# A change to a kernel

A Trainium2 kernel in raw Bass. Each change is traced through the code before it is run; then its result is given, and at the end why.

## The inputs

From the reference program:

~~~python
kernel_name = 'mk_flamingo_gated_d4_seqx_r8_74ab02'
~~~

The reference program's inputs, by name, type and shape:

~~~text
x: float32 [32, 128, 128]
ctx_2048: float32 [32, 128, 256]
itok_Bx1_68_817: int32 [32, 1]
mask_BxS2_fk1: float32 [32, 128]
mask_BxS2_if0: int32 [32, 128]
g_xattn: float32 [4]
g_ffn: float32 [4]
L0_xattn_W_src: float32 [256, 256]
L0_xattn_b_src: float32 [256]
L0_xattn_W_tgt: float32 [128, 128]
L0_xattn_b_tgt: float32 [128]
L0_xattn_W_out: float32 [128, 256]
L0_xattn_b_out: float32 [128]
L0_ffn_W_gate: float32 [128, 8]
L0_ffn_b_gate: float32 [8]
L0_ffn_W1: float32 [8, 128, 128]
L0_ffn_b1: float32 [8, 128]
L0_ffn_W2: float32 [8, 128, 128]
L0_ffn_b2: float32 [8, 128]
L1_xattn_W_in: float32 [128, 128]
L1_xattn_b_in: float32 [128]
L1_xattn_g_res: float32 [128]
L1_xattn_g_init: float32 [256]
L1_ffn_router_w: float32 [128, 16]
L1_ffn_wg_r: float32 [16, 128, 32]
L1_ffn_wu_r: float32 [16, 128, 32]
L1_ffn_wd_r: float32 [16, 32, 128]
L1_ffn_wg_s: float32 [2, 128, 64]
L1_ffn_wu_s: float32 [2, 128, 64]
L1_ffn_wd_s: float32 [2, 64, 128]
L2_xattn_Wq: float32 [128, 1024]
L2_xattn_Wkv: float32 [256, 2048]
L2_xattn_null_kv: float32 [2, 64]
L2_xattn_Wout: float32 [1024, 128]
L2_xattn_ln_scale: float32 [128]
L2_xattn_ln_bias: float32 [128]
L2_ffn_attention_mask: float32 [4, 1, 512, 512]
L2_ffn_position_ids: int32 [4, 512]
L2_ffn_router_w: float32 [128, 1]
L2_ffn_router_b: float32 [1]
L2_ffn_wq: float32 [128, 128]
L2_ffn_wk: float32 [128, 128]
L2_ffn_wv: float32 [128, 128]
L2_ffn_wo: float32 [128, 128]
L2_ffn_w1: float32 [128, 512]
L2_ffn_w2: float32 [512, 128]
L2_ffn_ln1: float32 [128]
L2_ffn_ln2: float32 [128]
L3_xattn_b: float32 [128]
L3_ffn_W_exp: float32 [128, 512]
L3_ffn_b_exp: float32 [512]
L3_ffn_up_weights: float32 [9, 256, 2, 2]
L3_ffn_up_bias: float32 [512]
L3_ffn_down_weights: float32 [9, 256, 2, 2]
L3_ffn_W_con: float32 [512, 128]
L3_ffn_b_con: float32 [128]
L3_ffn_down_bias: float32 [128]
~~~

## The kernel

This version passes the check below. Parts that the changes do not touch are left out, as marked.

~~~python
from contextlib import ExitStack
import concourse.bass as bass
from concourse import mybir
F32 = mybir.dt.float32
BF16 = mybir.dt.bfloat16
I32 = mybir.dt.int32
U32 = mybir.dt.uint32
ALU = mybir.AluOpType
ACT = mybir.ActivationFunctionType
AX = mybir.AxisListType
P = 128
NB = 32
D = 128
DC = 256
G4 = 4
# ... lines 16 to 22 left out
SEL = 16
KEEP = 15
def done(n):
    return n + BASE
def bc(ap, shape):
    return ap.broadcast_to(shape)
def setup_block(nc, K, A):
    with ExitStack() as c:
        def sb(name, shape, dt=F32):
            return c.enter_context(nc.sbuf_tensor(name, shape, dt))
        def sem(name):
            return c.enter_context(nc.semaphore(name))
# ... lines 35 to 125 left out
def ln_statistics(nc, K, v, chain):
# ... lines 127 to 140 left out
class Attention:
    def __init__(self, nc, c, tag, groups, seqs, first, extra, psum_steps, shared=()):
        self.groups, self.seqs, self.tag = groups, seqs, tag
        self.units = seqs * groups
        self.turns = NB // seqs
        self.sched, self.copies_first = [], []
        for i in range(first, first + self.units):
            steps, others = [], []
            for kind, j in (("T", i), ("S", i + 2), ("V", i - 1)):
                unit = j % self.units
# ... lines 151 to 159 left out
        def sem(name):
            return c.enter_context(nc.semaphore(f"{tag}_{name}"))
        self.scores_ready = sem("scores_ready")
        self.max_ready = sem("max_ready")
        self.shifted = sem("shifted")
        self.exp_ready = sem("exp_ready")
        self.turned = sem("turned")
        self.turned_copied = sem("turned_copied")
        self.summed = sem("summed")
        self.recip_ready = sem("recip_ready")
        self.null_ready = sem("null_ready")
        self.weighed = sem("weighed")
        self.normed = sem("normed")
        self.ln_chain = sem("ln_chain")
        self.rstd_ready = sem("rstd_ready")
        self.centred_ready = sem("centred_ready")
        self.xn_ready = sem("xn_ready")
        self.wait_carried = sem("wait_carried")
        self.x_done = sem("x_done")
        self.j_steps = [(ahead, s) for ahead, s in self.sched if s[0] in psum_steps]
        assert len(self.j_steps) % 2 == 0
        self.j_ready = {s: sem(f"ready_{s}") for s in psum_steps}
        self.copied = {s: sem(f"copied_{s}") for s in psum_steps}
        self.shared = shared
    def run(self, engine, step_of, copies_first=False):
        sched = self.copies_first if copies_first else self.sched
        for ahead, step in sched:
# ... lines 187 to 191 left out
        for ahead, step in sched:
            if not ahead:
                step_of(self.turns - 1, step)
    def unit(self, it, k, g):
        return self.units * it + self.groups * k + g
    def j_index(self, kind, k):
        return [s for _, s in self.j_steps].index((kind, k))
    def j_bank(self, kind, k):
        return self.j_index(kind, k) % 2
# ... lines 201 to 214 left out
        return done((2 if kind in self.shared else 1) * n)
def start_counts(engine, sems):
    for s in sems:
        engine.sem_inc(s, BASE)
class Buffers:
    pass
def attn_buffers(nc, c, tag):
    def sb(name, shape, dt=F32):
        return c.enter_context(nc.sbuf_tensor(f"{tag}_{name}", shape, dt))
    B = Buffers()
    B.shift = sb("shift", [P, 2, 4])
    B.exp = sb("exp", [P, 2, 4, P])
    B.expT = sb("expT", [P, 2, 4, P])
    B.max = sb("max", [P, 2, 4])
    B.rec = sb("rec", [P, 2, 4])
    B.null = sb("null", [P, 4, 4])
    B.sum = sb("sum", [P, 2, 4])
    return B
def pe_turn(nc, K, pe, a, B, it, k, g, ready):
    u = a.unit(it, k, g)
    s = (a.groups * k + g) % 2
    pe.wait_ge(ready, done(u + 1))
    pe.wait_ge(a.turned_copied, done(u - 1))
    for h in range(4):
        m = nc.tensor.transpose(K.T[:, s, h * P:(h + 1) * P], B.exp[:, s, h, :], K.w["ident"][:, :])
    m.then_inc(a.turned, 1)
def pe_values(nc, K, pe, a, B, it, k, g, values, width):
    u = a.unit(it, k, g)
    s = (a.groups * k + g) % 2
    pe.wait_ge(a.turned_copied, done(u + 1))
    pe.wait_ge(a.normed, done(u - 1))
    for h in range(4):
        m = nc.tensor.matmul(K.O[:, s, h * width:(h + 1) * width], B.expT[:, s, h, :], values(h),
                             start=True, stop=True)
    m.then_inc(a.summed, 1)
def dve_shift(nc, K, v, a, B, it, k, g, scale, clamp=False):
    u = a.unit(it, k, g)
    s = (a.groups * k + g) % 2
    scores = K.S[:, s, :].rearrange("p (h k) -> p h k", h=4)
    v.wait_ge(a.scores_ready, done(u + 1))
    v.wait_ge(a.exp_ready, done(u - 1))
    nc.vector.tensor_reduce(B.max[:, s, :], scores, AX.X, ALU.max).then_inc(a.max_ready, 1)
    v.wait_ge(a.max_ready, done(u + 1))
    if clamp:
        nc.vector.tensor_scalar(B.shift[:, s, :], B.max[:, s, :], 0.0, -scale, ALU.max, ALU.mult).then_inc(a.shifted, 1)
    else:
        nc.vector.tensor_scalar(B.shift[:, s, :], B.max[:, s, :], -scale, None, ALU.mult).then_inc(a.shifted, 1)
def act_exp(nc, K, act, a, B, it, k, g, scale, null=False):
    u = a.unit(it, k, g)
    s = (a.groups * k + g) % 2
    act.wait_ge(a.shifted, done(u + 1))
    if null:
        act.wait_ge(a.weighed, done(u - 3))
        nc.scalar.activation(B.null[:, g, :], B.shift[:, s, :], ACT.Exp).then_inc(a.null_ready, 1)
    act.wait_ge(a.turned, done(u - 1))
    for h in range(4):
        sums = {"accum_out": B.sum[:, s, h:h + 1]} if null else {}
        m = nc.scalar.activation(B.exp[:, s, h, :], K.S[:, s, h * P:(h + 1) * P], ACT.Exp, bias=B.shift[:, s, h:h + 1],
                                 scale=scale, **sums)
    m.then_inc(a.exp_ready, 1)
def act_copy_turned(nc, K, act, a, B, it, k, g):
    u = a.unit(it, k, g)
    s = (a.groups * k + g) % 2
    act.wait_ge(a.turned, done(u + 1))
    act.wait_ge(a.summed, done(u - 1))
    nc.scalar.copy(B.expT[:, s, :, :], K.T[:, s, :].rearrange("p (h k) -> p h k", h=4)).then_inc(a.turned_copied, 1)
def dve_norm(nc, K, v, a, B, it, k, g, out, width):
    u = a.unit(it, k, g)
    s = (a.groups * k + g) % 2
    o = K.O[:, s, 0:4 * width].rearrange("p (h w) -> p h w", h=4)
    v.wait_ge(a.summed, done(u + 1))
    nc.vector.reciprocal(B.rec[:, s, :].unsqueeze(2), o[:, :, width - 1:width]).then_inc(a.recip_ready, 1)
    v.wait_ge(a.recip_ready, done(u + 1))
    nc.vector.tensor_tensor(out, o[:, :, 0:width - 1], bc(B.rec[:, s, :].unsqueeze(2), [P, 4, width - 1]),
                            ALU.mult).then_inc(a.normed, 1)
def pool_rstd(nc, K, pool, ln_chain, rstd_ready):
    pool.wait_ge(ln_chain, 7)
    for own in (slice(0, G4), slice(G4, NB)):
        nc.gpsimd.tensor_tensor(K.rstd[:, own], K.var[:, own], K.neg_half[:, own], ALU.pow).then_inc(rstd_ready, 1)
def pool_normalise(nc, K, pool, a, xn, turn, k):
    b = a.seqs * turn + k
    own = bass.ds(b, 1)
    if k == 0:
        seqs = bass.ds(b, a.seqs)
        nc.gpsimd.tensor_tensor(K.rstd[:, seqs], K.var[:, seqs], K.neg_half[:, 0:a.seqs], ALU.pow).then_inc(a.rstd_ready, 1)
    pool.wait_ge(a.copied["x"], done(b - 1))
    pool.sem_inc(a.wait_carried, 1)
    nc.gpsimd.tensor_tensor(xn[:, k % 2, :], K.x[:, b, :], bc(K.mean[:, own], [P, D]), ALU.subtract).then_inc(a.centred_ready, 1)
    if k == 0:
        pool.wait_ge(a.rstd_ready, done(turn + 1))
    pool.wait_ge(a.centred_ready, done(b + 1))
    pool.sem_inc(a.wait_carried, 1)
# ... lines 307 to 492 stand in the diff
        turn(2 * pair + 1, 1, False)
    turn(TURNS4 - 2, 0, False)
    turn(TURNS4 - 1, 1, True)
def normalise4(nc, K, v, it, xn, xn_ready, used):
    v.wait_ge(used, done(it))
    for j in range(G4):
        b = 4 * it + j
        n = nc.vector.tensor_scalar(xn[:, j, :], K.x[:, b, :], K.mean[:, bass.ds(b, 1)], K.rstd[:, bass.ds(b, 1)],
                                    ALU.subtract, ALU.mult)
    n.then_inc(xn_ready, 1)
TOP2_STEPS = 5
def top2_buffers(sb, experts):
    return {"value": sb("top_value", [P, G4, 8]), "index": sb("top_index", [P, G4, 8], U32), "place": sb("top_place", [P, G4, 2]),
            "equal": sb("top_equal", [P, G4, 2, experts]), "chosen": sb("top_chosen", [P, G4, experts])}
def top2(nc, K, v, top, score, experts, at, step, carried):
    v.sem_inc(carried, 1)
    for j in range(G4):
        m = nc.vector.max(top["value"][:, j, :], score[:, j, :])
    m.then_inc(step, 1)
    v.wait_ge(step, at(1))
    v.sem_inc(carried, 1)
    for j in range(G4):
        m = nc.vector.max_index(top["index"][:, j, :], top["value"][:, j, :], score[:, j, :])
    m.then_inc(step, 1)
    v.wait_ge(step, at(2))
    nc.vector.tensor_copy(top["place"][:, :, :], top["index"][:, :, 0:2]).then_inc(step, 1)
    v.wait_ge(step, at(3))
    shape = [P, 2, experts]
    for j in range(G4):
        m = nc.vector.tensor_tensor(top["equal"][:, j, :, :], bc(K.w["iota_row"][:, 0:experts].unsqueeze(1), shape),
                                    bc(top["place"][:, j, :].unsqueeze(2), shape), ALU.is_equal)
    m.then_inc(step, 1)
    v.wait_ge(step, at(4))
    nc.vector.tensor_tensor(top["chosen"][:, :, :], top["equal"][:, :, 0, :], top["equal"][:, :, 1, :], ALU.add).then_inc(step, 1)
    v.wait_ge(step, at(5))
def layer0_ffn(nc, K, A):
    E = EXPERTS0
    with ExitStack() as c:
        def sb(name, shape, dt=F32):
            return c.enter_context(nc.sbuf_tensor(f"f0_{name}", shape, dt))
        def sem(name):
            return c.enter_context(nc.semaphore(f"f0_{name}"))
        xn = sb("xn", [P, G4, D])
        xnT = sb("xnT", [P, 2, G4 * P])
        score = sb("score", [P, G4, E])
        top = top2_buffers(sb, E)
# ... lines 539 to 544 left out
        ln_chain = sem("ln_chain")
        rstd_ready = sem("rstd_ready")
        xn_ready = sem("xn_ready")
# ... lines 548 to 555 left out
        bias_ready = sem("bias_ready")
# ... lines 557 to 563 left out
        with nc.Block() as block:
# ... lines 565 to 569 left out
            def _(pool):
                pool_rstd(nc, K, pool, ln_chain, rstd_ready)
                pool.wait_ge(up_loaded, 16)
                pool.wait_ge(K.w_loaded[7], K.w_count[7])
# ... lines 574 to 582 left out
                        m = nc.tensor.transpose(K.T[:, 0, j * P:(j + 1) * P], xn[:, j, :], K.w["ident"][:, :])
# ... lines 584 to 597 left out
                        m = nc.tensor.transpose(K.J[0:E, 1, j * P:(j + 1) * P], weight[:, s, j, :], K.w["ident"][:, :])
# ... lines 599 to 706 left out
                            nc.vector.tensor_tensor(K.hot[:, :, :], bc(K.w["ident"][:, :].unsqueeze(1), [P, NB, P]),
                                                    bc(K.plug[:, :].unsqueeze(2), [P, NB, P]), ALU.mult)
# ... lines 709 to 718 left out
def butterfly(nc, pool, rows, spare, w, fold, transposed):
    R = rows.shape[1]
    n = 0
    for r in range(R):
        src, dst = rows[:, r, :], spare[:, r, :]
        for stage in (reversed(range(9)) if transposed else range(9)):
# ... lines 725 to 738 left out
            src, dst = dst, src
# ... lines 740 to 743 left out
def layer1_attention(nc, K, A):
# ... lines 745 to 748 left out
    with ExitStack() as c:
        def sb(name, shape, dt=F32):
            return c.enter_context(nc.sbuf_tensor(f"l1_{name}", shape, dt))
        def sem(name):
            return c.enter_context(nc.semaphore(f"l1_{name}"))
# ... lines 754 to 766 left out
        ln_chain = sem("ln_chain")
# ... lines 768 to 774 left out
        turned = sem("turned")
        hT_ready = sem("hT_ready")
        sum_ready = sem("sum_ready")
        x_done = sem("x_done")
        with nc.Block() as block:
# ... lines 780 to 837 left out
            def _(pool):
                start_counts(pool, [scales_ready])
                pool.wait_ge(pre, 9)
                with pool.Fori(0, TURNS4) as it:
                    own = bass.ds(G4 * it, G4)
# ... lines 843 to 855 left out
                def turn(it, s, last):
                    if not last:
                        prepare(it + 1, 1 - s)
# ... lines 859 to 873 left out
                        m = nc.tensor.transpose(K.T[:, s, j * P:(j + 1) * P], hn[:, j, :], K.w["ident"][:, :])
# ... lines 875 to 892 left out
def layer1_ffn(nc, K, A):
    E = EXPERTS1
    CH = 5
    with ExitStack() as c:
        def sb(name, shape, dt=F32):
            return c.enter_context(nc.sbuf_tensor(f"f1_{name}", shape, dt))
        def sem(name):
            return c.enter_context(nc.semaphore(f"f1_{name}"))
        xn = sb("xn", [P, G4, D])
        xnT = sb("xnT", [P, 2, G4 * P])
# ... lines 903 to 905 left out
        top = top2_buffers(sb, E)
# ... lines 907 to 914 left out
        ln_chain = sem("ln_chain")
        rstd_ready = sem("rstd_ready")
        xn_ready = sem("xn_ready")
# ... lines 918 to 922 left out
        exp_ready = sem("exp_ready")
# ... lines 924 to 932 left out
        x_done = sem("x_done")
# ... lines 934 to 937 left out
        with nc.Block() as block:
# ... lines 939 to 956 left out
                        m = nc.tensor.transpose(K.J[:, 0, j * P:(j + 1) * P], xn[:, j, :], K.w["ident"][:, :])
# ... lines 958 to 967 left out
                        m = nc.tensor.transpose(K.J[0:E, 0, j * P:(j + 1) * P], comb[:, j, :], K.w["ident"][:, :])
# ... lines 969 to 1007 left out
            def _(act):
# ... lines 1009 to 1018 left out
                def exp(it):
# ... lines 1020 to 1042 left out
            def _(v):
# ... lines 1044 to 1063 left out
                def step(it, n, ins):
# ... lines 1065 to 1115 left out
def layer2_attention(nc, K, A):
    H, HD, NT = 16, 64, 8
    UNITS = 2 * NB
    HALF = NT // 2
    scale = float(HD) ** -0.5
    with ExitStack() as c:
        def sb(name, shape, dt=F32):
            return c.enter_context(nc.sbuf_tensor(f"l2_{name}", shape, dt))
        def sem(name):
            return c.enter_context(nc.semaphore(f"l2_{name}"))
        ctxT = sb("ctxT", [P, 4, 2, P])
        xn = sb("xn", [P, 2, D])
        xnT = sb("xnT", [P, 2, P])
        qT = sb("qT", [P, 2, NT, P])
        kT = sb("kT", [P, 2, NT, P])
        vals = sb("vals", [P, 2, NT, P])
        exp = sb("exp", [P, 2, NT, P + 1])
        expT = sb("expT", [P, NT, P])
        attnT = sb("attnT", [P, 2, NT, P])
        top = sb("top", [P, 2, NT])
        rec = sb("rec", [P, 2, NT])
        xb = sb("xb", [P, 2, D])
# ... lines 1138 to 1145 left out
        ctx_loaded = [sem(f"ctx_loaded{k}") for k in range(4)]
        prepared = sem("prepared")
        ln_chain = sem("ln_chain")
        rstd_ready = sem("rstd_ready")
        xn_ready = sem("xn_ready")
        x_turned = sem("x_turned")
        xT_copied = sem("xT_copied")
        k_ready = sem("k_ready")
        k_copied = sem("k_copied")
        q_ready = sem("q_ready")
        q_copied = sem("q_copied")
        v_ready = sem("v_ready")
        v_copied = sem("v_copied")
        scores_ready = sem("scores_ready")
        max_ready = sem("max_ready")
        clamped = sem("clamped")
        shifted = sem("shifted")
        exp_ready = sem("exp_ready")
        sum_ready = sem("sum_ready")
        recip_ready = sem("recip_ready")
        weighed = sem("weighed")
        turned = sem("turned")
        turned_copied = sem("turned_copied")
        summed = sem("summed")
        attn_copied = sem("attn_copied")
        o_ready = sem("o_ready")
# ... lines 1172 to 1174 left out
        xb_ready = sem("xb_ready")
        x_done = sem("x_done")
# ... lines 1177 to 1212 left out
                def turn_x(b):
                    pe.wait_ge(xn_ready, b + 1)
                    pe.wait_ge(k_copied, 2 * b + 2)
                    nc.tensor.transpose(K.J[:, 1, 0:P], xn[:, b % 2, :], ident[:, :]).then_inc(x_turned, 1)
# ... lines 1217 to 1236 left out
                def turn(b, i):
                    u = 2 * b + i
                    pe.wait_ge(weighed, u + 1)
                    need(pe, turned_copied, u)
                    for n in range(NT):
                        m = nc.tensor.transpose(K.T[:, n // HALF, (n % HALF) * P:(n % HALF + 1) * P], exp[:, u % 2, n, 0:P], ident[:, :])
                    m.then_inc(turned, 1)
# ... lines 1244 to 1374 left out
                def copy_keys(b, i):
                    act.wait_ge(k_ready, 2 * b + i + 1)
                    nc.scalar.activation(kT[:, b % 2, HALF * i:HALF * i + HALF, :], tiles(K.J[:, i, :]), ACT.Identity,
                                         bias=neg_nullk[:, 0:1]).then_inc(k_copied, 1)
                def copy_x(b):
                    act.wait_ge(x_turned, b + 1)
                    nc.scalar.copy(xnT[:, b % 2, :], K.J[:, 1, 0:P]).then_inc(xT_copied, 1)
                def copy_query(b, i):
                    act.wait_ge(q_ready, 2 * b + i + 1)
                    nc.scalar.copy(qT[:, b % 2, HALF * i:HALF * i + HALF, :], tiles(K.J[:, 1, :])).then_inc(q_copied, 1)
                def exponent(b, i):
                    u = 2 * b + i
                    act.wait_ge(shifted, u + 1)
                    nc.scalar.activation(exp[:, u % 2, :, :], exp[:, u % 2, :, :], ACT.Exp, scale=scale).then_inc(exp_ready, 1)
                def copy_turned(b, i):
                    act.wait_ge(turned, 2 * b + i + 1)
                    nc.scalar.copy(expT[:, :, :], K.T[:, :, :].rearrange("p a (h k) -> p (a h) k", k=P)).then_inc(turned_copied, 1)
# ... lines 1392 to 1425 left out
                def rstd(own):
                    nc.gpsimd.tensor_tensor(K.rstd[:, own], K.var[:, own], K.neg_half[:, own], ALU.pow).then_inc(rstd_ready, 1)
                def normalise(b):
                    pool.wait_ge(rstd_ready, 1 if b < G4 else 2)
                    need(pool, x_turned, b - 1)
                    nc.gpsimd.tensor_scalar(xn[:, b % 2, :], K.x[:, b, :], K.mean[:, b:b + 1], K.rstd[:, b:b + 1],
                                            ALU.subtract, ALU.mult).then_inc(xn_ready, 1)
# ... lines 1433 to 1443 left out
                def residual(b):
                    need(pool, x_done, b - 1)
                    nc.gpsimd.tensor_tensor(xb[:, b % 2, :], K.x[:, b, :], gbias[:, :], ALU.add).then_inc(xb_ready, 1)
# ... lines 1447 to 1464 left out
def layer2_ffn(nc, K, A):
    NG, GB = 4, 8
    H, HD = 16, 8
    W = HD + 1
# ... lines 1469 to 1474 left out
    with ExitStack() as c:
        def sb(name, shape, dt=F32):
            return c.enter_context(nc.sbuf_tensor(f"f2_{name}", shape, dt))
        def sem(name):
            return c.enter_context(nc.semaphore(f"f2_{name}"))
        xn = sb("xn", [P, NB, D])
        big = sb("big", [P, NB, P])
        big2 = sb("big2", [P, NB, P])
        kz = big2[:, :, :].rearrange("p (s h) t -> p s h t", s=2)
# ... lines 1484 to 1487 left out
        top = sb("top", [NB, SEL])
# ... lines 1489 to 1496 left out
        turns = sb("turns", [P, 4, 4])
# ... lines 1498 to 1512 left out
        qT = sb("qT", [P, NG, P])
        kT = sb("kT", [P, NG, P])
        vx = sb("vx", [P, NG, H, W])
# ... lines 1516 to 1521 left out
        ln_chain = sem("ln_chain")
# ... lines 1523 to 1537 left out
        x_done = sem("x_done")
# ... lines 1539 to 1548 left out
        B = attn_buffers(nc, c, "f2a")
# ... lines 1550 to 1570 left out
                nc.tensor.transpose(K.S[0:NB, 0, 0:P], wr[:, :], K.w["ident"][:, :]).then_inc(event["router_turned"], 1)
# ... lines 1572 to 1588 left out
                    nc.tensor.transpose(K.T[:, 0, g * P:(g + 1) * P], xsT[:, g, :], K.w["ident"][:, :])
                for g in range(NG):
                    m = nc.tensor.transpose(K.T[:, 1, g * RC:(g + 1) * RC], tabT[0:RC, g, :], K.w["ident"][0:RC, 0:RC])
# ... lines 1592 to 1604 left out
                    m = nc.tensor.transpose(K.J[:, 0, g * P:(g + 1) * P], rope[:, g, 0:H, :], K.w["ident"][:, :])
                m.then_inc(event["q_turned"], 1)
                for g in range(NG):
                    m = nc.tensor.transpose(K.T[:, 0, g * P:(g + 1) * P], rope[:, g, H:2 * H, :], K.w["ident"][:, :])
# ... lines 1609 to 1625 left out
                    m = nc.tensor.transpose(K.J[:, 0, g * P:(g + 1) * P], attn[:, g, :], K.w["ident"][:, :])
# ... lines 1627 to 1635 left out
                        m = nc.tensor.transpose(K.T[:, t % 2, j * P:(j + 1) * P], big[:, G4 * t + j, :], K.w["ident"][:, :])
# ... lines 1637 to 1639 left out
                    m = nc.tensor.transpose(K.J[:, 0, g * P:(g + 1) * P], sq[:, g, :], K.w["ident"][:, :])
# ... lines 1641 to 1700 left out
                nc.gpsimd.tensor_tensor(K.rstd[:, :], K.var[:, :], K.neg_half[:, :], ALU.pow).then_inc(event["rstd"], 1)
# ... lines 1702 to 1848 left out
def need(engine, sem, n):
    if n > 0:
        engine.wait_ge(sem, n)
def layer3_attention(nc, K, A):
    H, HD = 16, 8
    UNITS = 2 * NB
    C = 32
    with ExitStack() as c:
        def sb(name, shape, dt=F32):
            return c.enter_context(nc.sbuf_tensor(f"l3_{name}", shape, dt))
        def sem(name):
            return c.enter_context(nc.semaphore(f"l3_{name}"))
        kT = sb("kT", [P, 4, P])
        kz = sb("kz", [P, 2, 4, P])
        head4 = sb("head4", [P, 4])
        vx = sb("vx", [P, 2, H, C])
        xn = sb("xn", [P, 2, D])
        qT = sb("qT", [P, 2, P])
        top = sb("top", [P, 2, 8])
        exp = sb("exp", [P, 2, 8, P])
        expT = sb("expT", [P, 2, 8, P])
        sums = sb("sums", [P, 4, P])
        rec = sb("rec", [P, 2, H])
        upd = sb("upd", [P, 2, D])
        ln_chain = sem("ln_chain")
        rstd_ready = sem("rstd_ready")
        keys_loaded = [sem(f"keys_loaded{k}") for k in range(4)]
        constants_set = sem("constants_set")
        keys_ready = sem("keys_ready")
        values_ready = sem("values_ready")
        xn_ready = sem("xn_ready")
        xn_turned = sem("xn_turned")
        query_ready = sem("query_ready")
        scores_ready = sem("scores_ready")
        max_ready = sem("max_ready")
        shifted = sem("shifted")
        exp_ready = sem("exp_ready")
# ... lines 1886 to 1907 left out
                def turn_x(b):
                    pe.wait_ge(xn_ready, b + 1)
                    need(pe, normed, b - 3)
                    nc.tensor.transpose(K.O[:, 1, 0:P], xn[:, b % 2, :], ident[:, :]).then_inc(xn_turned, 1)
# ... lines 1912 to 1926 left out
                def turn(u):
                    pe.wait_ge(exp_ready, u + 1)
                    need(pe, turned_copied, u)
                    for i in range(8):
                        m = nc.tensor.transpose(K.T[:, i // 4, (i % 4) * P:(i % 4 + 1) * P], exp[:, u % 2, i, :], ident[:, :])
                    m.then_inc(turned, 1)
# ... lines 1933 to 1992 left out
                def statistics(b):
                    v.wait_ge(x_done, b + 1)
                    nc.vector.bn_stats(K.st6[:, b, :], K.x[:, b, :])
# ... lines 1996 to 2009 left out
                def copy_query(b):
                    act.wait_ge(xn_turned, b + 1)
                    need(act, scores_ready, 2 * (b - 1))
                    nc.scalar.mul(qT[:, b % 2, :], K.O[:, 1, 0:P], float(HD) ** -0.5).then_inc(query_ready, 1)
                def exponent(u):
                    act.wait_ge(shifted, u + 1)
                    nc.scalar.activation(exp[:, u % 2, :, :], exp[:, u % 2, :, :], ACT.Exp).then_inc(exp_ready, 1)
                def copy_turned(u):
                    act.wait_ge(turned, u + 1)
                    need(act, summed, u - 1)
                    nc.scalar.copy(expT[:, u % 2, :, :], K.T[:, :, :].rearrange("p a (h k) -> p (a h) k", k=P)).then_inc(turned_copied, 1)
# ... lines 2021 to 2039 left out
                def normalise(b):
                    pool.wait_ge(rstd_ready, 1 if b < G4 else 2)
                    need(pool, xn_turned, b - 1)
                    nc.gpsimd.tensor_scalar(xn[:, b % 2, :], K.x[:, b, :], K.mean[:, b:b + 1], K.rstd[:, b:b + 1],
                                            ALU.subtract, ALU.mult).then_inc(xn_ready, 1)
                def keys(b):
                    pool.wait_ge(keys_loaded[b % 4], 16 * (b // 4) + 16)
                    need(pool, scores_ready, 2 * (b - 1))
                    nc.gpsimd.tensor_tensor(kz[:, b % 2, :, :], bc(kT[:, b % 4, :].unsqueeze(1), [P, 4, P]),
                                            bc(head4[:, :].unsqueeze(2), [P, 4, P]), ALU.mult).then_inc(keys_ready, 1)
# ... lines 2050 to 2074 left out
        def sb(name, shape, dt=F32):
            return c.enter_context(nc.sbuf_tensor(f"f3_{name}", shape, dt))
        def sem(name):
            return c.enter_context(nc.semaphore(f"f3_{name}"))
# ... lines 2079 to 2253 left out
def program(nc, A, out):
    with ExitStack() as c:
        def sb(name, shape, dt=F32):
            return c.enter_context(nc.sbuf_tensor(name, shape, dt))
        def ps(name):
            return c.enter_context(nc.psum_tensor(name, [P, 2, 512], F32))
        def sem(name):
            return c.enter_context(nc.semaphore(name))
# ... lines 2262 to 2279 left out
        weights.update({name: early.enter_context(nc.sbuf_tensor("w_" + name, shapes[name], F32)) for name in shapes
# ... lines 2281 to 2389 left out
~~~

## The check

Each version is built for the chip and then run in the instruction-level simulator with its race detector on. The run must end, and the outputs must be finite and agree with the reference within bounds. A version can fail by a data race, a semaphore race, a deadlock, NaN or inf, wrong values, a read of memory that it has not written, or a refusal by the build. The simulator fills memory that was never written with NaN and refuses most reads of bytes that still belong to an earlier tile.

## Change 1, to the kernel above

~~~diff
--- before.py
+++ after.py
@@ -307,186 +307,299 @@
     nc.gpsimd.tensor_tensor(xn[:, k % 2, :], xn[:, k % 2, :], bc(K.rstd[:, own], [P, D]), ALU.mult).then_inc(a.xn_ready, 1)
 def layer0_attention(nc, K, A):
     H, HD = 8, 16
-    W = HD + 1
+    HALF = H // 2
+    C = 32
+    scale = float(HD) ** -0.5
     with ExitStack() as c:
         def sb(name, shape, dt=F32):
             return c.enter_context(nc.sbuf_tensor(f"l0_{name}", shape, dt))
         def sem(name):
             return c.enter_context(nc.semaphore(f"l0_{name}"))
-        extra = (("u", 3), ("v", -1), ("k", -5), ("q", -3), ("o", 4), ("x", -4))
-        a = Attention(nc, c, "l0", 2, 4, 3, extra, ("k", "v", "x", "q", "u", "o"))
-        B = attn_buffers(nc, c, "l0")
         ctxT = sb("ctxT", [P, 4, 2, P])
         mask_bc = sb("mask_bc", [P, NB, P])
-        mask_col = sb("mask_col", [P, NB])
+        neg_rows = sb("neg_rows", [P, NB * P], BF16)
+        head4 = sb("head4", [P, HALF])
+        w_pad = sb("w_pad", [P, 2, D])
+        b_v = sb("b_v", [P, 1])
+        b_v_all = sb("b_v_all", [P, P])
+        gate_bias = sb("gate_bias", [P, D])
         xn = sb("xn", [P, 2, D])
         xnT = sb("xnT", [P, 4, P])
         qT = sb("qT", [P, 2, P])
         kT = sb("kT", [P, 2, P])
-        kz = sb("kz", [P, 2, H, P])
-        vx = sb("vx", [P, 2, H, W])
-        upd = sb("upd", [P, 2, D])
-        updT = sb("updT", [P, 2, D])
+        kz = sb("kz", [P, 2, HALF, P])
+        vx = sb("vx", [P, 3, H, C])
+        top = sb("top", [P, 2, H])
+        exp = sb("exp", [P, 2, H, P])
+        expT = sb("expT", [P, H, P])
+        rec = sb("rec", [P, 2 * P])
+        updT = sb("updT", [P, 2, 2, P])
+        xb = sb("xb", [P, 2, D])
         ctx_loaded = [sem(f"ctx_loaded{k}") for k in range(4)]
-        neg_row = sb("neg_row", [1, NB * P], BF16)
         mask_loaded = sem("mask_loaded")
+        cleared = sem("cleared")
         neg_moved = sem("neg_moved")
+        w_pad_loaded = sem("w_pad_loaded")
+        b_v_loaded = sem("b_v_loaded")
+        constants_set = sem("constants_set")
+        bias_summed = sem("bias_summed")
+        bias_ready = sem("bias_ready")
+        ln_chain = sem("ln_chain")
+        rstd_ready = sem("rstd_ready")
+        xn_ready = sem("xn_ready")
+        x_turned = sem("x_turned")
+        xT_copied = sem("xT_copied")
+        k_ready = sem("k_ready")
+        k_copied = sem("k_copied")
         keys_ready = sem("keys_ready")
-        ones_set = sem("ones_set")
+        v_ready = sem("v_ready")
+        v_copied = sem("v_copied")
+        q_ready = sem("q_ready")
+        q_copied = sem("q_copied")
+        scores_ready = sem("scores_ready")
+        max_ready = sem("max_ready")
+        shifted = sem("shifted")
+        exp_ready = sem("exp_ready")
+        turned = sem("turned")
+        turned_copied = sem("turned_copied")
+        summed = sem("summed")
+        recip_ready = sem("recip_ready")
+        upd_ready = sem("upd_ready")
+        o_ready = sem("o_ready")
+        xb_ready = sem("xb_ready")
+        x_done = sem("x_done")
         with nc.Block() as block:
             @block.sync
             def _(sp):
+                context = A["ctxT"].rearrange("b (c p) t -> p b c t", p=P)
+                def load_context(b):
+                    need(sp, v_ready, b - 3)
+                    sp.dma_start(ctxT[:, b % 4, :, :], context[:, b, :, :]).then_inc(ctx_loaded[b % 4], 16)
+                sp.dma_start(b_v[:, :], A["b_srcv"].rearrange("o p -> p o")).then_inc(b_v_loaded, 16)
+                load_context(0)
                 mv = A["mask_BxS2_fk1"].rearrange("(o b) k -> o b k", o=1)
-                sp.dma_start(mask_bc[:, :, :], bc(mv, [P, NB, P])).then_inc(mask_loaded, 16)
-                sp.dma_start(mask_col[:, :], A["maskT"]).then_inc(mask_loaded, 16)
-                sp.dma_start(neg_row[0:1, :].rearrange("o (b k) -> o b k", b=NB), K.neg32[:, :]).then_inc(neg_moved, 16)
-                context = A["ctxT"].rearrange("b (c p) t -> p b c t", p=P)
+                for i in range(4):
+                    own = slice(8 * i, 8 * i + 8)
+                    sp.dma_start(mask_bc[:, own, :], bc(mv[:, own, :], [P, 8, P])).then_inc(mask_loaded, 16)
+                sp.wait_ge(cleared, 2)
+                for e in range(2):
+                    sp.dma_start(neg_rows[64 * e:64 * e + 1, :].rearrange("o (b k) -> o b k", b=NB), K.neg32[:, :]).then_inc(neg_moved, 16)
+                for h in range(H):
+                    g, j = divmod(h, 4)
+                    sp.dma_start(w_pad[C * j:C * j + HD, g, :], A["w_out0T"][D + HD * h:D + HD * h + HD, :]).then_inc(w_pad_loaded, 16)
                 for turn in range(TURNS4):
                     for b in range(4 * turn, 4 * turn + 4):
-                        sp.wait_ge(a.copied["v"], done(b - 3))
-                        sp.dma_start(ctxT[:, b % 4, :, :], context[:, b, :, :]).then_inc(ctx_loaded[b % 4], 16)
+                        if b > 0:
+                            load_context(b)
                     if turn + 1 < len(WEIGHTS):
                         K.load_weights(sp, turn + 1)
                     own = slice(G4 * turn, G4 * turn + G4)
                     sp.dma_start(K.ctx[:, own, :], A["ctx_2048"].rearrange("b p f -> p b f")[:, own, :]).then_inc(K.ctx_loaded, 16)
             @block.tensor
             def _(pe):
-                start_counts(pe, [a.scores_ready, a.turned, a.summed, *a.j_ready.values()])
+                ident = K.w["ident"]
                 pe.wait_ge(K.w_loaded[0], K.w_count[0])
-                pe.wait_ge(neg_moved, 16)
-                def step_of(it, step):
-                    kind, k = step[0], step[1]
-                    b = 4 * it + k
-                    if kind in a.copied:
-                        a.wait_bank(pe, it, kind, k)
-                        J = K.J[:, a.j_bank(kind, k), 0:P]
-                    if kind == "k":
-                        pe.wait_ge(ctx_loaded[k], 16 * it + 16)
-                        for j in range(2):
-                            m = nc.tensor.matmul(J, K.w["w_src"][:, j, 0:D], ctxT[:, k, j, :], start=(j == 0), stop=(j == 1))
-                    elif kind == "v":
-                        for j in range(2):
-                            nc.tensor.matmul(J, ctxT[:, k, j, :], K.w["w_src"][:, j, D:2 * D], start=(j == 0), stop=False)
-                        m = nc.tensor.matmul(J, K.ones_row[0:1, :], K.w["b_srcv"][0:1, :], start=False, stop=True)
-                    elif kind == "x":
-                        pe.wait_ge(a.xn_ready, done(b + 1))
-                        m = nc.tensor.transpose(J, xn[:, k % 2, :], K.w["ident"][:, :])
-                    elif kind == "q":
-                        pe.wait_ge(a.copied["x"], done(4 * it + k + 1))
-                        m = nc.tensor.matmul(J, K.w["w_tgt"][:, :], xnT[:, k, :], start=True, stop=True)
-                    elif kind == "u":
-                        pe.wait_ge(a.normed, done(a.unit(it, k, 1) + 1))
-                        m = nc.tensor.transpose(J, upd[:, k % 2, :], K.w["ident"][:, :])
-                    elif kind == "o":
-                        pe.wait_ge(a.copied["u"], done(4 * it + k + 1))
-                        nc.tensor.matmul(J, xnT[:, k, :], K.w["w_out0"][:, 0, :], start=True, stop=False)
-                        nc.tensor.matmul(J, K.ones_row[0:1, :], K.w["b_out0"][0:1, :], start=False, stop=False)
-                        m = nc.tensor.matmul(J, updT[:, k % 2, :], K.w["w_out0"][:, 1, :], start=False, stop=True)
-                    elif kind == "S":
-                        g = step[2]
-                        u = a.unit(it, k, g)
-                        s = (2 * k + g) % 2
-                        if g == 0:
-                            pe.wait_ge(a.copied["q"], done(4 * it + k + 1))
-                            pe.wait_ge(keys_ready, done(4 * it + k + 1))
-                        pe.wait_ge(a.exp_ready, done(u - 1))
-                        neg = bc(neg_row[0:1, bass.ds((4 * it + k) * P, P)].unsqueeze(1), [1, 4, P])
-                        nc.tensor.matmul(K.S[:, s, :], qT[:, k % 2, :], kz[:, k % 2, 4 * g:4 * g + 4, :],
-                                         start=True, stop=False)
-                        nc.tensor.matmul(K.S[:, s, :], K.ones_bf[0:1, :], neg, start=False, stop=True)\
-                            .then_inc(a.scores_ready, 1)
-                    elif kind == "T":
-                        pe_turn(nc, K, pe, a, B, it, k, step[2], a.exp_ready)
-                    elif kind == "V":
-                        g = step[2]
-                        if g == 0:
-                            pe.wait_ge(a.copied["v"], done(4 * it + k + 1))
-                        pe_values(nc, K, pe, a, B, it, k, g, lambda h: vx[:, k % 2, 4 * g + h, :], W)
-                    if kind in a.copied:
-                        m.then_inc(a.j_ready[kind], 1)
-                a.run(pe, step_of)
+                def turn_x(b):
+                    pe.wait_ge(xn_ready, b + 1)
+                    need(pe, x_done, b - 3)
+                    nc.tensor.transpose(K.J[:, 0, 0:P], xn[:, b % 2, :], ident[:, :]).then_inc(x_turned, 1)
+                def keys(b):
+                    pe.wait_ge(ctx_loaded[b % 4], 16 * (b // 4) + 16)
+                    need(pe, q_copied, b)
+                    for j in range(2):
+                        m = nc.tensor.matmul(K.J[:, 1, 0:P], K.w["w_src"][:, j, 0:D], ctxT[:, b % 4, j, :], start=(j == 0), stop=(j == 1))
+                    m.then_inc(k_ready, 1)
+                def values(b):
+                    pe.wait_ge(xT_copied, b + 1)
+                    for j in range(2):
+                        m = nc.tensor.matmul(K.J[:, 0, 0:P], ctxT[:, b % 4, j, :], K.w["w_src"][:, j, D:2 * D], start=(j == 0), stop=(j == 1))
+                    m.then_inc(v_ready, 1)
+                def query(b):
+                    pe.wait_ge(xT_copied, b + 1)
+                    pe.wait_ge(k_copied, b + 1)
+                    nc.tensor.matmul(K.J[:, 1, 0:P], K.w["w_tgt"][:, :], xnT[:, b % 4, :], start=True, stop=True).then_inc(q_ready, 1)
+                def score(b):
+                    pe.wait_ge(q_copied, b + 1)
+                    pe.wait_ge(keys_ready, b + 1)
+                    need(pe, shifted, b)
+                    for e in range(2):
+                        own = slice(64 * e, 64 * e + 64)
+                        nc.tensor.matmul(K.S[:, e, :], qT[own, b % 2, :], kz[own, b % 2, :, :], start=True, stop=False)
+                    for e in range(2):
+                        own = slice(64 * e, 64 * e + 64)
+                        neg = bc(neg_rows[own, b * P:(b + 1) * P].unsqueeze(1), [64, HALF, P])
+                        m = nc.tensor.matmul(K.S[:, e, :], K.ones_bf[own, :], neg, start=False, stop=True)
+                    m.then_inc(scores_ready, 1)
+                def turn(b):
+                    pe.wait_ge(exp_ready, b + 1)
+                    need(pe, turned_copied, b)
+                    for h in range(H):
+                        m = nc.tensor.transpose(K.T[:, h // 4, (h % 4) * P:(h % 4 + 1) * P], exp[:, b % 2, h, :], ident[:, :])
+                    m.then_inc(turned, 1)
+                def attend(b):
+                    pe.wait_ge(turned_copied, b + 1)
+                    pe.wait_ge(v_copied, b + 1)
+                    need(pe, upd_ready, b - 1)
+                    for h in range(H):
+                        g, j = divmod(h, 4)
+                        nc.tensor.matmul(K.O[C * j:C * j + C, b % 2, g * P:(g + 1) * P], vx[:, b % 3, h, :], expT[:, h, :],
+                                         start=True, stop=True)
+                    for h in range(H):
+                        g, j = divmod(h, 4)
+                        m = nc.tensor.matmul(K.O[C * j:C * j + C, b % 2, 2 * P + g * P:2 * P + (g + 1) * P], K.ones_f[:, 0:C],
+                                             expT[:, h, :], start=True, stop=True)
+                    m.then_inc(summed, 1)
+                def project(b):
+                    pe.wait_ge(upd_ready, b + 1)
+                    pe.wait_ge(v_copied, min(b + 4, NB))
+                    need(pe, x_done, b)
+                    nc.tensor.matmul(K.J[:, 0, 0:P], xnT[:, b % 4, :], K.w["w_out0"][:, 0, :], start=True, stop=False)
+                    for g in range(2):
+                        m = nc.tensor.matmul(K.J[:, 0, 0:P], updT[:, b % 2, g, :], w_pad[:, g, :], start=False, stop=(g == 1))
+                    m.then_inc(o_ready, 1)
+                pe.wait_ge(constants_set, 3)
+                nc.tensor.matmul(K.O[:, 0, 0:P], b_v_all[:, :], K.w["w_out0"][:, 1, :], start=True, stop=False)
+                nc.tensor.matmul(K.O[:, 0, 0:P], K.ones_row[0:1, :], K.w["b_out0"][0:1, :], start=False, stop=True).then_inc(bias_summed, 1)
+                turn_x(0)
+                keys(0)
+                values(0)
+                query(0)
+                pe.wait_ge(neg_moved, 32)
+                pe.wait_ge(bias_ready, 1)
+                for b in range(NB + 2):
+                    if b < NB:
+                        score(b)
+                    if b + 1 < NB:
+                        turn_x(b + 1)
+                        keys(b + 1)
+                        values(b + 1)
+                    if 0 < b <= NB:
+                        turn(b - 1)
+                    if b + 1 < NB:
+                        query(b + 1)
+                    if b == 2:
+                        pe.wait_ge(w_pad_loaded, 16 * H)
+                    if b > 1:
+                        project(b - 2)
+                    if 0 < b <= NB:
+                        attend(b - 1)
             @block.vector
             def _(v):
-                start_counts(v, [a.max_ready, a.shifted, a.recip_ready, a.normed, a.x_done,
-                                 a.copied["k"], a.copied["q"], a.copied["o"]])
-                nc.vector.memset(vx[:, :, :, HD:W], 1.0).then_inc(ones_set, 1)
-                ln_statistics(nc, K, v, a.ln_chain)
+                nc.vector.memset(neg_rows[:, :], 0.0).then_inc(cleared, 1)
+                nc.vector.memset(w_pad[:, :, :], 0.0).then_inc(cleared, 1)
+                ln_statistics(nc, K, v, ln_chain)
+                nc.vector.memset(vx[:, :, :, HD:C], 0.0).then_inc(constants_set, 1)
                 v.wait_ge(K.w_loaded[0], K.w_count[0])
-                v.wait_ge(mask_loaded, 32)
+                nc.vector.tensor_reduce(head4[:, :], K.w["head16"][:, :].rearrange("p (e l) -> p l e", e=2), AX.X, ALU.add)\
+                    .then_inc(constants_set, 1)
+                v.wait_ge(b_v_loaded, 16)
+                nc.vector.tensor_scalar(b_v_all[:, :], K.ones_f[:, :], b_v[:, 0:1], None, ALU.mult).then_inc(constants_set, 1)
                 v.wait_ge(K.gates_ready, 1)
-                def step_of(it, step):
-                    kind, k = step[0], step[1]
-                    b = 4 * it + k
-                    if kind in ("k", "q"):
-                        v.wait_ge(a.j_ready[kind], done(b + 1))
-                        if kind == "k":
-                            v.wait_ge(keys_ready, done(b - 1))
-                        else:
-                            v.wait_ge(a.scores_ready, done(a.unit(it, k, 1) + 1 - 4))
-                        dst, bias = (kT, K.w["b_srck"]) if kind == "k" else (qT, K.w["b_tgt"])
-                        nc.vector.scalar_tensor_tensor(
-                            out=dst[:, k % 2, :], in0=K.J[:, a.j_bank(kind, k), 0:P], scalar=bias[:, 0:1],
-                            in1=mask_bc[:, b, :], op0=ALU.add, op1=ALU.mult).then_inc(a.copied[kind], 1)
-                    elif kind == "S":
-                        dve_shift(nc, K, v, a, B, it, k, step[2], float(HD) ** -0.5)
-                    elif kind == "V":
-                        g = step[2]
-                        if g == 0:
-                            v.wait_ge(a.copied["u"], done(b - 1))
-                        dve_norm(nc, K, v, a, B, it, k, g,
-                                 upd[:, k % 2, 64 * g:64 * g + 64].rearrange("p (h d) -> p h d", h=4), W)
-                    elif kind == "o":
-                        v.wait_ge(a.j_ready[kind], done(b + 1))
-                        nc.vector.scalar_tensor_tensor(
-                            out=K.x[:, b, :], in0=K.J[:, a.j_bank(kind, k), 0:P], scalar=K.tg[:, 0:1],
-                            in1=K.x[:, b, :], op0=ALU.mult, op1=ALU.add).then_inc(a.copied["o"], 1)
-                        v.wait_ge(a.copied["o"], done(b + 1))
-                        nc.vector.bn_stats(K.st6[:, b, :], K.x[:, b, :])
-                a.run(v, step_of)
+                v.wait_ge(bias_summed, 1)
+                nc.vector.tensor_scalar(gate_bias[:, :], K.O[:, 0, 0:P], K.tg[:, 0:1], None, ALU.mult).then_inc(bias_ready, 1)
+                grid = K.S[:, :, :].rearrange("p a (h k) -> p (a h) k", k=P)
+                def copy_query(b):
+                    if b % 8 == 0:
+                        v.wait_ge(mask_loaded, 16 * (b // 8) + 16)
+                    v.wait_ge(q_ready, b + 1)
+                    nc.vector.scalar_tensor_tensor(out=qT[:, b % 2, :], in0=K.J[:, 1, 0:P], scalar=K.w["b_tgt"][:, 0:1],
+                                                   in1=mask_bc[:, b, :], op0=ALU.add, op1=ALU.mult).then_inc(q_copied, 1)
+                def shift(b):
+                    s = b % 2
+                    v.wait_ge(scores_ready, b + 1)
+                    nc.vector.tensor_reduce(top[:, s, :], grid, AX.X, ALU.max).then_inc(max_ready, 1)
+                    v.wait_ge(max_ready, b + 1)
+                    nc.vector.tensor_tensor(exp[:, s, :, :], grid, bc(top[:, s, :].unsqueeze(2), [P, H, P]), ALU.subtract)\
+                        .then_inc(shifted, 1)
+                def divide(b):
+                    v.wait_ge(summed, b + 1)
+                    nc.vector.reciprocal(rec[:, :], K.O[:, b % 2, 2 * P:4 * P]).then_inc(recip_ready, 1)
+                    v.wait_ge(recip_ready, b + 1)
+                    nc.vector.tensor_tensor(updT[:, b % 2, :, :].rearrange("p g t -> p (g t)"), K.O[:, b % 2, 0:2 * P], rec[:, :], ALU.mult)\
+                        .then_inc(upd_ready, 1)
+                def finish(b):
+                    v.wait_ge(o_ready, b + 1)
+                    v.wait_ge(xb_ready, b + 1)
+                    nc.vector.scalar_tensor_tensor(out=K.x[:, b, :], in0=K.J[:, 0, 0:P], scalar=K.tg[:, 0:1], in1=xb[:, b % 2, :],
+                                                   op0=ALU.mult, op1=ALU.add).then_inc(x_done, 1)
+                def statistics(b):
+                    v.wait_ge(x_done, b + 1)
+                    nc.vector.bn_stats(K.st6[:, b, :], K.x[:, b, :])
+                copy_query(0)
+                for b in range(NB + 2):
+                    if b < NB:
+                        shift(b)
+                    if b + 1 < NB:
+                        copy_query(b + 1)
+                    if b > 1:
+                        finish(b - 2)
+                    if 0 < b <= NB:
+                        divide(b - 1)
+                    if b > 1:
+                        statistics(b - 2)
             @block.scalar
             def _(act):
-                start_counts(act, [a.exp_ready, a.turned_copied, a.copied["x"], a.copied["v"], a.copied["u"]])
-                act.wait_ge(mask_loaded, 32)
-                act.wait_ge(ones_set, 1)
-                def step_of(it, step):
-                    kind, k = step[0], step[1]
-                    b = 4 * it + k
-                    if kind in ("x", "u"):
-                        act.wait_ge(a.j_ready[kind], done(b + 1))
-                        act.wait_ge(a.copied["o"], done(b - 3 if kind == "x" else b - 1))
-                        nc.scalar.copy(xnT[:, k, :] if kind == "x" else updT[:, k % 2, :], K.J[:, a.j_bank(kind, k), 0:P])\
-                            .then_inc(a.copied[kind], 1)
-                    elif kind == "v":
-                        act.wait_ge(a.j_ready[kind], done(b + 1))
-                        act.wait_ge(a.summed, done(a.unit(it, k, 1) + 1 - 4))
-                        nc.scalar.mul(vx[:, k % 2, :, 0:HD], K.J[:, a.j_bank(kind, k), 0:P].rearrange("p (h d) -> p h d", h=H),
-                                      mask_col[:, bass.ds(b, 1)]).then_inc(a.copied["v"], 1)
-                    elif kind == "S":
-                        act_exp(nc, K, act, a, B, it, k, step[2], float(HD) ** -0.5)
-                    elif kind == "T":
-                        act_copy_turned(nc, K, act, a, B, it, k, step[2])
-                a.run(act, step_of, copies_first=True)
+                act.wait_ge(constants_set, 1)
+                def copy_x(b):
+                    act.wait_ge(x_turned, b + 1)
+                    nc.scalar.copy(xnT[:, b % 4, :], K.J[:, 0, 0:P]).then_inc(xT_copied, 1)
+                def copy_keys(b):
+                    act.wait_ge(k_ready, b + 1)
+                    need(act, keys_ready, b - 1)
+                    nc.scalar.activation(kT[:, b % 2, :], K.J[:, 1, 0:P], ACT.Identity, bias=K.w["b_srck"][:, 0:1]).then_inc(k_copied, 1)
+                def copy_values(b):
+                    act.wait_ge(v_ready, b + 1)
+                    nc.scalar.copy(vx[:, b % 3, :, 0:HD], K.J[:, 0, 0:P].rearrange("p (h d) -> p h d", h=H)).then_inc(v_copied, 1)
+                def exponent(b):
+                    act.wait_ge(shifted, b + 1)
+                    nc.scalar.activation(exp[:, b % 2, :, :], exp[:, b % 2, :, :], ACT.Exp, scale=scale).then_inc(exp_ready, 1)
+                def copy_turned(b):
+                    act.wait_ge(turned, b + 1)
+                    nc.scalar.copy(expT[:, :, :], K.T[:, :, :].rearrange("p a (h k) -> p (a h) k", k=P)).then_inc(turned_copied, 1)
+                for b in range(NB + 1):
+                    if b == 0:
+                        copy_x(0)
+                        copy_keys(0)
+                        copy_values(0)
+                    else:
+                        exponent(b - 1)
+                    if b + 1 < NB:
+                        copy_x(b + 1)
+                        copy_keys(b + 1)
+                        copy_values(b + 1)
+                    if b > 0:
+                        copy_turned(b - 1)
             @block.gpsimd
             def _(pool):
-                start_counts(pool, [keys_ready, a.rstd_ready, a.centred_ready, a.xn_ready])
-                pool.wait_ge(a.ln_chain, 7)
-                pool.wait_ge(K.w_loaded[0], K.w_count[0])
-                pool_normalise(nc, K, pool, a, xn, 0, 0)
-                def keys_and_rows(it, k):
-                    b = 4 * it + k
-                    pool.wait_ge(a.copied["k"], done(b + 1))
-                    pool.wait_ge(a.scores_ready, done(2 * b - 2))
-                    nc.gpsimd.tensor_tensor(kz[:, k % 2, :, :], bc(kT[:, k % 2, :].unsqueeze(1), [P, H, P]),
-                                            bc(K.w["head16"][:, :].unsqueeze(2), [P, H, P]), ALU.mult).then_inc(keys_ready, 1)
-                    if k < 3:
-                        pool_normalise(nc, K, pool, a, xn, it, k + 1)
-                    elif not isinstance(it, int):
-                        pool_normalise(nc, K, pool, a, xn, it + 1, 0)
-                with pool.Fori(0, a.turns - 1) as it:
-                    for k in range(4):
-                        keys_and_rows(it, k)
-                for k in range(4):
-                    keys_and_rows(a.turns - 1, k)
+                pool.wait_ge(ln_chain, 7)
+                def rstd(own):
+                    nc.gpsimd.tensor_tensor(K.rstd[:, own], K.var[:, own], K.neg_half[:, own], ALU.pow).then_inc(rstd_ready, 1)
+                def normalise(b):
+                    pool.wait_ge(rstd_ready, 1 if b < G4 else 2)
+                    need(pool, x_turned, b - 1)
+                    nc.gpsimd.tensor_scalar(xn[:, b % 2, :], K.x[:, b, :], K.mean[:, b:b + 1], K.rstd[:, b:b + 1],
+                                            ALU.subtract, ALU.mult).then_inc(xn_ready, 1)
+                def mask_keys(b):
+                    pool.wait_ge(k_copied, b + 1)
+                    need(pool, scores_ready, b - 1)
+                    nc.gpsimd.tensor_tensor(kz[:, b % 2, :, :], bc(kT[:, b % 2, :].unsqueeze(1), [P, HALF, P]),
+                                            bc(head4[:, :].unsqueeze(2), [P, HALF, P]), ALU.mult).then_inc(keys_ready, 1)
+                def residual(b):
+                    need(pool, x_done, b - 1)
+                    nc.gpsimd.tensor_tensor(xb[:, b % 2, :], K.x[:, b, :], gate_bias[:, :], ALU.add).then_inc(xb_ready, 1)
+                rstd(slice(0, G4))
+                normalise(0)
+                normalise(1)
+                pool.wait_ge(constants_set, 2)
+                mask_keys(0)
+                rstd(slice(G4, NB))
+                pool.wait_ge(bias_ready, 1)
+                for b in range(NB):
+                    if b + 1 < NB:
+                        if b > 0:
+                            normalise(b + 1)
+                        mask_keys(b + 1)
+                    residual(b)
 def run_turns(engine, turn):
     with engine.Fori(0, TURNS4 // 2 - 1) as pair:
         turn(2 * pair, 0, False)
~~~

### Trace

1. Inventory of the diff, all inside `layer0_attention`.
 - Sizes: `HALF` = 4 and `C` = 32; the `Attention` schedule and `attn_buffers` go.
 - New SBUF: `neg_rows`, `head4`, `w_pad`, `b_v`, `b_v_all`, `gate_bias`, `top`, `exp`, `expT`, `rec`, `xb`. `vx` has three slots, `updT` has two halves.
 - Sync: context loads are throttled by `v_ready`. The mask arrives as four DMAs on `mask_loaded`; two DMAs raise `neg_moved`, eight raise `w_pad_loaded`.
 - TensorE: `J` bank 0 carries x, values and projection; bank 1 carries keys and query. `S` holds one bank per half, `T` eight transposes, `O` one slot per sequence.
 - VectorE: clears, constants, query copy, shift, division, `finish`, statistics.
 - ScalarE: copies of x, keys and values, then exponent and turned copy.
 - GpSimd: rstd, normalisation, masked keys and residual.

2. Context slots. `load_context(4)` waits `v_ready` 1, so `keys(0)` and `values(0)` have finished reading slot 0. Its semaphore had one earlier DMA, already awaited by `keys(0)` at 16. At b=31 the wait is 28, so slot 3's user 27 is finished. Four semaphores keep each wait to one DMA in flight. Closed.

3. Mask loading. Sync issues four copies back to back, i=0..3, each with `.then_inc(mask_loaded, 16)`, and has no wait between them. The reader is `copy_query`: `if b % 8 == 0: v.wait_ge(mask_loaded, 16 * (b // 8) + 16)`. At b=0 the threshold is 16, at b=8 it is 32, at b=16 it is 48, at b=24 it is 64. Does 16 identify the first piece? Four DMAs can contribute to it, for a possible total of 64.

4. The Trainium skill's DMA page says that a DMA's engines finish independently and that two DMAs in flight on one semaphore let a threshold pass before the earlier one has landed. It also says completion is not FIFO per issuing engine. Thus the wait for 16 at b=0 can be met by increments of pieces 1, 2 or 3, while `mask_bc[:, 0:8, :]` is unfinished. Only the wait for 64 identifies every piece. The removed code issued two mask DMAs and waited for 32, the full total. This is a real ambiguous wait, at the first `copy_query(0)`.

5. Other shared DMA semaphores. `neg_moved` has two DMAs and the reader waits 32. `w_pad_loaded` has eight and the reader waits 128. `b_v_loaded` has one and waits 16. These totals are unambiguous. Both destinations of the first two were memset before: `sp.wait_ge(cleared, 2)` orders them.

6. Constants. VectorE increments `constants_set` from the `vx` padding, `head4`, then `b_v_all`. ScalarE waits 1 for padding, GpSimd waits 2 for `head4`, TensorE waits 3 for `b_v_all`. They come from one FIFO engine, so the thresholds identify prefixes. `O` bank 0 is released by `bias_ready` before attention. Closed.

7. `J` bank 0, first trips. `values(0)` writes it and ScalarE's `copy_values(0)` reads it, raising `v_copied` to 1. TensorE then runs `query(0)`, `score(0)` and `turn_x(1)`. `turn_x(1)` waits `xn_ready` 2; `need(pe, x_done, -2)` waits nothing. `query(0)` needs `xT_copied` 1 and `k_copied` 1, both from ScalarE operations before `copy_values(0)`. `score(0)` needs `q_copied` 1 and `keys_ready` 1, which also derive from earlier operations. Does anything carry `v_copied` to `turn_x(1)`? Neither `neg_moved` nor `bias_ready` does. So the transpose into bank 0 is unordered with the ScalarE read of that bank.

8. Second trip of the same bank. `turn_x(2)` has `need(pe, x_done, -1)`, again no wait. `score(1)` needs `keys_ready` 2, which follows `copy_keys(1)` but precedes `copy_values(1)`. The second read is unordered too. For `turn_x(3)`, `attend(0)` has waited `turned_copied` 1; ScalarE's `copy_turned(0)` follows `copy_values(2)`, so that trip is ordered. From `turn_x(4)` on, `x_done` 1 and the wait `v_copied` 4 in `project(0)` close the reuse.

9. `J` bank 1. `keys(1)` waits `q_copied` 1, so the query copy has read it. `query(1)` waits `k_copied` 2. The same alternation holds at 16 and 31. Closed.

10. Scores. The two halves use `S` banks 0 and 1, so row tiles 0..63 and 64..127 write different banks. `score(b)` waits `shifted` b before overwriting either. Of the row stride 64, only rows 0 and 64 of `neg_rows` are non-zero, so each half adds the penalty once if `K.ones_bf` is all ones; its declaration is left out.

11. Buffers deeper in the pipe. `shift(2)` rewrites `exp` slot 0 after `score(2)`, which follows `turn(0)` on TensorE, whose matmuls complete in order. `copy_turned(1)` rewrites `expT` after `turn(1)`, which follows `attend(0)`. `copy_values(3)` reuses `vx` slot 0 after `values(3)`, in trip 2, and `attend(0)` was in trip 1. `divide(2)` reuses `updT` slot 0 after `attend(2)`, which follows `project(0)`. All close.

12. Values and shapes. `attend` starts output partitions at 0, 32, 64, 96 and writes 32 each. Padding columns of `vx` are zero, the denominators are positive sums, and `w_pad` padding rows are zero. `copy_x(4)` reuses `xnT` slot 0 after `turn_x(4)`, which waits `x_done` 1, hence `project(0)`. In the last trips, `project(31)` waits `v_copied` 32 and can proceed. No wait cycle appears.

13. Weighing. Two ordering faults stand. The mask wait for 16 among four concurrent increments of 16 is met at `copy_query(0)`, before `score(0)` and hence before the unordered `turn_x(1)`. If same-queue DMAs were taken as ordered, the `J` bank race would be the one reported. The forecast is a failure, with the ambiguous `mask_loaded` wait expected first.

Verdict before the run: it fails with a semaphore race (chance of passing: 12 in 100).

### Result

The version failed with a semaphore race.

~~~text
SemaphoreRace: DVE (I-2122) waits for semaphore $125 l0_mask_loaded >= 16, which can be met by SP (I-214) (incremented it to 16) and also by SP (I-217) (incremented it to 64): on hardware the wait may pass after either.
~~~

## Trying a fix

Step 4 found it: DVE's `l0_mask_loaded >= 16` is `copy_query(0)`; SP's I-214 and I-217 belong to the four unordered mask DMAs. Each piece needs its own semaphore, which keeps piecewise loading. Steps 7 and 8 also require `turn_x(b)` to wait for `v_copied`.

~~~diff
--- before.py
+++ after.py
@@ -337,5 +337,5 @@
         xb = sb("xb", [P, 2, D])
         ctx_loaded = [sem(f"ctx_loaded{k}") for k in range(4)]
-        mask_loaded = sem("mask_loaded")
+        mask_loaded = [sem(f"mask_loaded{i}") for i in range(4)]
         cleared = sem("cleared")
         neg_moved = sem("neg_moved")
@@ -381,5 +381,5 @@
                 for i in range(4):
                     own = slice(8 * i, 8 * i + 8)
-                    sp.dma_start(mask_bc[:, own, :], bc(mv[:, own, :], [P, 8, P])).then_inc(mask_loaded, 16)
+                    sp.dma_start(mask_bc[:, own, :], bc(mv[:, own, :], [P, 8, P])).then_inc(mask_loaded[i], 16)
                 sp.wait_ge(cleared, 2)
                 for e in range(2):
@@ -403,4 +403,5 @@
                     pe.wait_ge(xn_ready, b + 1)
                     need(pe, x_done, b - 3)
+                    need(pe, v_copied, b)
                     nc.tensor.transpose(K.J[:, 0, 0:P], xn[:, b % 2, :], ident[:, :]).then_inc(x_turned, 1)
                 def keys(b):
@@ -501,5 +502,5 @@
                 def copy_query(b):
                     if b % 8 == 0:
-                        v.wait_ge(mask_loaded, 16 * (b // 8) + 16)
+                        v.wait_ge(mask_loaded[b // 8], 16)
                     v.wait_ge(q_ready, b + 1)
                     nc.vector.scalar_tensor_tensor(out=qT[:, b % 2, :], in0=K.J[:, 1, 0:P], scalar=K.w["b_tgt"][:, 0:1],
~~~

Each mask semaphore now has one DMA, so 16 names its piece. `turn_x(b)` waits until `copy_values(b - 1)` has read `J` bank 0; that copy precedes `exponent(b - 1)` and depends on no later TensorE step, so no cycle arises. Three more semaphores are needed, which likely fit. A fault behind the early stop, or numerical disagreement from the dropped key and value masks, remains possible, but a pass is the likelier end. Chance of passing: 83 in 100.

The patched version passed the check.

The run confirms that the patched version passes the check (not run on a chip). The patch cures the mask wait: 16 on `mask_loaded[i]` now has one source. The added `need(pe, v_copied, b)` orders `J` bank 0, but no run tested that hunk alone. It gives up the overlap of `turn_x(1)` and `turn_x(2)` with the preceding value copies, which was the hazard; the mask still loads in four pieces. The printed lines show no other place to mend, but `K.ctx_loaded` also takes one DMA per turn, and the lines that wait on it are left out.

## Why change 1 failed

A threshold proves that one DMA has landed only if no other DMA's increments can fill it. The rule comes from the message and from the Trainium skill's DMA page, already cited in step 4. Before the change, a wait for the full total of both mask loads protected the readers.

A chip could be harmed: the query copy could multiply by mask bytes that have not arrived. No chip run is shown (not run).

The trace in hindsight. The forecast was right, by the reported cause. Steps 3 and 4 decided it. The result settles the doubt in step 13 about same-queue DMAs: the checker does not take the increments of these mask DMAs on `mask_loaded` as ordered. A DMA's packets may be spread over engines, and nothing is ordered across those.

The second fault, in steps 7 and 8, recounts correctly: `b - 3` gives -2 and -1 there, so `need` waits for nothing. The patched version does not have it, because it adds `need(pe, v_copied, b)`. That fault alone was not run, and no message named it. Step 10 left the contents of `K.ones_bf` open, since its declaration is left out.

To carry over. When one DMA load is split into several on one semaphore, check each wait against the sum of all increments that the semaphore can receive, leaving out those that are ordered after the wait or after the increments that it counts. A threshold below that sum does not identify which piece has landed, even when one queue issued them all.
